# A change to a kernel

A Trainium2 kernel in Tile for eight cores. Each change is traced through the code before it is run; then its result is given, and at the end why.

## The inputs

From the reference program:

~~~python
kernel_name = 'mk_decoder_postln_d1_seqx_r8_105677'
~~~

The reference program's inputs, by name, type and shape, before any split over the cores:

~~~text
x: bfloat16 [32, 128, 128]
ctx_1024: bfloat16 [32, 128, 128]
L0_attn_wq: bfloat16 [16, 128, 8]
L0_attn_bq: bfloat16 [16, 1, 8]
L0_attn_wk: bfloat16 [16, 128, 8]
L0_attn_bk: bfloat16 [16, 1, 8]
L0_attn_wv: bfloat16 [16, 128, 8]
L0_attn_bv: bfloat16 [16, 1, 8]
L0_attn_wo: bfloat16 [128, 128]
L0_attn_bo: bfloat16 [128]
L0_xattn_Wk: bfloat16 [8, 8]
L0_xattn_Wq: bfloat16 [8, 8]
L0_xattn_Wv: bfloat16 [8, 8]
L0_xattn_Wo: bfloat16 [128, 128]
L0_ffn_W1: bfloat16 [512, 128]
L0_ffn_b1: bfloat16 [512]
L0_ffn_W2: bfloat16 [128, 512]
L0_ffn_b2: bfloat16 [128]
~~~

## The kernel

This version passes the check below.

~~~python
import numpy as np
import ml_dtypes
from concourse import mybir
import concourse.bass as bass
from concourse.libnrt import PhysicalAddress, get_dma_mask_from_physical, logical_to_physical_core_id
BF = mybir.dt.bfloat16
F32 = mybir.dt.float32
F16 = mybir.dt.float16
ACT = mybir.ActivationFunctionType
ALU = mybir.AluOpType
AX = mybir.AxisListType
SQ8 = float(1.0 / np.sqrt(8.0))
EPS = 1e-5
def input_shard_spec():
    s = ("core_a", "core_b", "hbm")
    return {"x": (s, None, None), "ctx_1024": (s, None, None)}
def _consts():
    p = np.arange(128)
    ident = np.eye(128, dtype=np.float32)
    blk = ((p[:, None] // 8) == (p[None, :] // 8)).astype(np.float32)
    mask4 = (((p[:, None] // 8) % 4) == np.arange(4)[None, :]).astype(np.float32)
    cb = np.concatenate([ident, blk], axis=1).astype(ml_dtypes.bfloat16)
    cf = np.concatenate([ident, mask4], axis=1).astype(np.float32)
    return cb, cf
def kernel(tc, ins, outs):
    nc = tc.nc
    x, ctx = ins["x"], ins["ctx_1024"]
    out = outs[0]
    cb_np, cf_np = _consts()
    cb_d = nc.inline_tensor(cb_np, name="cb_tab")
    cf_d = nc.inline_tensor(cf_np, name="cf_tab")
    from contextlib import ExitStack
    es = ExitStack()
    cst = es.enter_context(tc.sbuf_pool(name="cst", bufs=1))
    wk2 = es.enter_context(tc.sbuf_pool(name="wk2", bufs=2))
    wk4 = es.enter_context(tc.sbuf_pool(name="wk4", bufs=4))
    ps_s = es.enter_context(tc.psum_pool(name="ps_s", bufs=3))
    ps_m = es.enter_context(tc.psum_pool(name="ps_m", bufs=1))
    def T(shape, dt, name):
        return cst.tile(shape, dt, name=name)
    x_sb = T([128, 4, 128], BF, "x_sb")
    ctx_sb = T([128, 4, 128], BF, "ctx_sb")
    blk_sb = T([128, 128], BF, "blk_sb")
    idf_sb = T([128, 128], F32, "idf_sb")
    mask4 = T([128, 4], F32, "mask4")
    wq_sb = T([128, 16, 8], BF, "wq_sb")
    wk_sb = T([128, 16, 8], BF, "wk_sb")
    w16 = T([16, 2, 128, 8], BF, "w16")
    wv_sb = T([128, 16, 8], BF, "wv_sb")
    bv_sb = T([128, 128], BF, "bv_sb")
    wo_sb = T([128, 128], BF, "wo_sb")
    xwo_sb = T([128, 128], BF, "xwo_sb")
    xw8 = T([8, 3, 8], BF, "xw8")
    w1_sb = T([128, 4, 128], BF, "w1_sb")
    b1_sb = T([128, 4], BF, "b1_sb")
    w2_sb = T([128, 512], BF, "w2_sb")
    b2_sb = T([128, 128], BF, "b2_sb")
    rows = T([128, 3, 128], BF, "rows")
    E0 = T([128, 512], BF, "E0")
    idb_t = T([128, 128], BF, "idb")
    idb = idb_t[:]
    idf = idf_sb[:]
    blk = blk_sb[:]
    PE_, ACT_, DVE_, POOL_, SP_ = (mybir.EngineType.PE, mybir.EngineType.Activation, mybir.EngineType.DVE,
                                   mybir.EngineType.Pool, mybir.EngineType.SP)
    def psb(shape, dt, name):
        return ps_s.tile(shape, dt, name=name, tag="s")
    M = [ps_m.tile([128, 512], F32, name=f"M{i}") for i in range(2)]
    def bfv(i, lo, n):
        return M[i][:, lo:lo + n // 2].bitcast(BF)
    ms = tc.manual_schedule(engines={PE_, ACT_, DVE_})
    ms.__enter__()
    ms2 = tc.manual_schedule(engines={POOL_, SP_})
    ms2.__enter__()
    nc.vector.memset(rows[:], 0.0)
    xr = x[:, :, :].rearrange("b t d -> t b d")
    nc.sync.dma_start(x_sb[:, 0:1, :], xr[:, 0:1, :])
    nc.sync.dma_start(w16[:, 0], ins["L0_attn_wq"][:, :, :])
    nc.sync.dma_start(w16[:, 1], ins["L0_attn_wk"][:, :, :])
    for i, nm in enumerate(("L0_attn_bq", "L0_attn_bk")):
        nc.sync.dma_start(rows[0:1, i, :], ins[nm][:, :, :].rearrange("h o e -> o (h e)"))
    nc.sync.dma_start(x_sb[:, 1:4, :], xr[:, 1:4, :])
    nc.sync.dma_start(wv_sb[:], ins["L0_attn_wv"][:, :, :].rearrange("h d e -> d h e"))
    nc.sync.dma_start(bv_sb[:], ins["L0_attn_bv"][:, :, :].rearrange("h o e -> (h o e)").partition_broadcast(128))
    nc.sync.dma_start(wo_sb[:], ins["L0_attn_wo"][:, :])
    nc.sync.dma_start(rows[0:1, 2, :], ins["L0_attn_bo"][:].unsqueeze(0))
    nc.sync.dma_start(xw8[:, 0, :], ins["L0_xattn_Wk"][:, :])
    nc.sync.dma_start(xw8[:, 1, :], ins["L0_xattn_Wq"][:, :])
    nc.sync.dma_start(xw8[:, 2, :], ins["L0_xattn_Wv"][:, :])
    nc.sync.dma_start(ctx_sb[:], ctx[:, :, :].rearrange("b t d -> t b d"))
    nc.sync.dma_start(blk_sb[:], cb_d[:, 128:256])
    nc.sync.dma_start(xwo_sb[:], ins["L0_xattn_Wo"][:, :])
    nc.sync.dma_start(w1_sb[:], ins["L0_ffn_W1"][:, :].rearrange("(c p) d -> p c d", p=128))
    nc.sync.dma_start(w2_sb[:], ins["L0_ffn_W2"][:, :])
    nc.sync.dma_start(idf_sb[:], cf_d[:, 0:128])
    nc.sync.dma_start(b1_sb[:], ins["L0_ffn_b1"][:].rearrange("(c p) -> p c", p=128))
    nc.sync.dma_start(b2_sb[:], ins["L0_ffn_b2"][:].partition_broadcast(128))
    warm = T([128, 1], F32, "warm")
    nc.vector.memset(warm[:], 0.0)
    nc.vector.memset(E0[:], 0.0)
    nc.vector.memset(E0[0:1, 0:384], 1.0)
    wdump = T([128, 1], F32, "wdump")
    nc.scalar.activation(wdump[:], warm[:], ACT.Exp)
    nc.gpsimd.memset(idb, 0.0)
    nc.gpsimd.affine_select(out=idb, in_=idb, compare_op=ALU.not_equal, fill=1.0, base=0,
                            pattern=[[-1, 128]], channel_multiplier=1)
    nhalf = T([128, 4], F32, "nhalf")
    nc.gpsimd.memset(nhalf[:], -0.5)
    eps4 = T([128, 4], F32, "eps4")
    nc.gpsimd.memset(eps4[:], EPS)
    V9 = T([128, 4, 16, 9], BF, "V9")
    C9 = T([128, 4, 16, 9], BF, "C9")
    nc.gpsimd.memset(V9[:, :, :, 8:9], 1.0)
    nc.gpsimd.memset(C9[:, :, :, 8:9], 1.0)
    ally = [T([128, 8, 256], BF, f"ally{j}") for j in range(2)]
    r127 = T([2, 128], F32, "r127")
    nc.gpsimd.memset(r127[:], 1.0 / 127.0)
    neg = T([128, 512], F16, "neg")
    nc.gpsimd.memset(neg[:], -1536.0)
    c1536 = T([128, 1], F32, "c1536")
    nc.gpsimd.memset(c1536[:], 1536.0)
    c0255 = T([128, 2], F32, "c0255")
    nc.gpsimd.memset(c0255[:, 0:1], 0.0)
    nc.gpsimd.memset(c0255[:, 1:2], 255.0)
    wq2 = wq_sb[:].rearrange("p h e -> p (h e)")
    wk2_ = wk_sb[:].rearrange("p h e -> p (h e)")
    wv2 = wv_sb[:].rearrange("p h e -> p (h e)")
    xT = T([128, 512], BF, "xT")
    Qm = T([128, 4, 512], BF, "Qm")
    QT = T([128, 256], BF, "QT")
    KT = T([128, 512], BF, "KT")
    woT = T([128, 128], BF, "woT")
    uwq = psb([128, 8, 16], BF, "uwq")
    uwk = psb([128, 8, 16], BF, "uwk")
    uc = psb([128, 2, 512], F32, "uc")
    def filler(t, n, w=512):
        for _ in range(n):
            nc.tensor.matmul(t[:, 0:w], E0[:, 384:512], E0[:, 0:w], start=True, stop=True)
    filler(uc[:, 0, :], 2)
    b0 = slice(0, 128)
    b1 = slice(128, 256)
    b13 = slice(128, 512)
    nc.tensor.transpose(bfv(0, 0, 128), x_sb[:, 0, :], idb)
    for i, uw in enumerate((uwq, uwk)):
        for e in range(8):
            nc.tensor.transpose(uw[:, e, :], w16[:, i, :, e], idb[0:16, 0:16])
    filler(uc[:, 0, :], 1)
    ua = psb([128, 128], F32, "ua")
    ub = psb([128, 128], F32, "ub")
    nc.vector.tensor_reduce(mask4[:], idb.rearrange("p (g j e) -> p j g e", g=4, j=4), AX.XY, ALU.add)
    nc.vector.tensor_copy(xT[:, b0], bfv(0, 0, 128))
    nc.vector.tensor_copy(wq_sb[:], uwq[:].rearrange("d e h -> d h e"))
    nc.scalar.activation(wk_sb[:], uwk[:].rearrange("d e h -> d h e"), ACT.Copy)
    nc.tensor.matmul(ua[:], wq2, xT[:, b0], start=True, stop=False)
    nc.tensor.matmul(ua[:], rows[:, 0, :], E0[:, b0], start=False, stop=True)
    nc.tensor.matmul(ub[:], wk2_, xT[:, b0], start=True, stop=False)
    nc.tensor.matmul(ub[:], rows[:, 1, :], E0[:, b0], start=False, stop=True)
    def qmask(o, src):
        nc.vector.tensor_tensor(o, src.unsqueeze(1).to_broadcast([128, 4, 128]),
                                mask4[:].unsqueeze(2).to_broadcast([128, 4, 128]), ALU.mult)
    qmask(Qm[:, :, b0], ua[:])
    nc.scalar.activation(KT[:, b0], ub[:], ACT.Copy)
    for b in range(1, 4):
        nc.tensor.transpose(bfv(1, 0, 384)[:, 128 * (b - 1):128 * b], x_sb[:, b, :], idb)
    nc.vector.tensor_copy(xT[:, b13], bfv(1, 0, 384))
    KKm = T([128, 4, 512], BF, "KKm")
    x1 = T([128, 4, 128], BF, "x1")
    x1T = T([128, 4, 128], BF, "x1T")
    x2 = T([128, 4, 128], F32, "x2")
    stat = T([128, 2, 3], F32, "stat")
    wo2T = T([128, 128], BF, "wo2T")
    PT, units, On, OT, Ysb, rd, mv, rs = {}, {}, {}, {}, {}, {}, {}, {}
    def S(k):
        n, u = k // 2, k % 2
        t = units[k] = psb([128, 2, 4, 128], F32, "sc")
        bs = slice(128 * (n % 4), 128 * (n % 4) + 128)
        if n < 4:
            for g in (2 * u, 2 * u + 1):
                r = slice(32 * g, 32 * g + 32)
                nc.tensor.matmul(t[:, g % 2], KT[r, bs], Qm[r, :, bs], start=True, stop=True, tile_position=(32 * g, 0))
        else:
            for j in range(4):
                for g in (2 * u, 2 * u + 1):
                    r = slice(32 * g, 32 * g + 32)
                    nc.tensor.matmul(t[:, g % 2, j, :], KKm[r, j, bs], x1T[r, n - 4, :], start=True, stop=True,
                                     tile_position=(32 * g, 0))
    def Ex(k):
        n, u = k // 2, k % 2
        if u == 0:
            PT[n] = wk4.tile([128, 2, 8, 128], BF, name="PT", tag="PT")
        nc.scalar.activation(PT[n][:, u].rearrange("p h q -> p (h q)"),
                             units[k][:].rearrange("p a h q -> p (a h q)"), ACT.Exp, scale=SQ8)
    def AV(n, hs=range(16)):
        Vn = V9 if n < 4 else C9
        for h in hs:
            nc.tensor.matmul(M[0][:, 9 * h:9 * h + 9], PT[n][:, h // 8, h % 8, :], Vn[:, n % 4, h, :],
                             start=True, stop=True)
    O = M[0][:, 0:144].rearrange("p (h e) -> p h e", e=9)
    rdall = T([128, 8, 16], F32, "rdall")
    def recip(n):
        nc.vector.reciprocal(rdall[:, n, :], O[:, :, 8])
    def omul(n):
        On[n] = wk2.tile([128, 16, 8], BF, name="On", tag="On")
        nc.vector.tensor_tensor(On[n][:], O[:, :, 0:8], rdall[:, n, :].unsqueeze(2).to_broadcast([128, 16, 8]), ALU.mult)
    def OTt(n):
        nc.tensor.transpose(bfv(1, 320, 128), On[n][:].rearrange("p h e -> p (h e)"), idb)
    def OTc(n):
        OT[n] = wk2.tile([128, 128], BF, name="OT", tag="OT")
        nc.vector.tensor_copy(OT[n][:], bfv(1, 320, 128))
    def Yp(n):
        return M[1][:, 128 * (n % 2):128 * (n % 2) + 128]
    def WO(n):
        Y = Yp(n)
        if n < 4:
            nc.tensor.matmul(Y, E0[:, 0:128], rows[:, 2, :], start=True, stop=False)
            nc.tensor.matmul(Y, xT[:, 128 * n:128 * n + 128], idb, start=False, stop=False)
            nc.tensor.matmul(Y, OT[n][:], woT[:], start=False, stop=True)
        elif n < 7:
            nc.tensor.matmul(Y, OT[n][:], wo2T[:], start=True, stop=True)
        else:
            nc.tensor.matmul(Y, x1T[:, n - 4, :], idb, start=True, stop=False)
            nc.tensor.matmul(Y, OT[n][:], wo2T[:], start=False, stop=True)
    Yv = {}
    def yadd(n):
        if n == 7:
            Yv[n] = Yp(n)
        elif n < 4:
            Ysb[n] = wk2.tile([128, 128], F32, name="Ysb", tag="Ysb")
            nc.vector.tensor_copy(Ysb[n][:], Yp(n))
            Yv[n] = Ysb[n][:]
        else:
            Ysb[n] = wk2.tile([128, 128], F32, name="Ysb", tag="Ysb")
            nc.vector.tensor_tensor(Ysb[n][:], Yp(n), x1[:, n - 4, :], ALU.add)
            Yv[n] = Ysb[n][:]
    sts, ves, mms = {}, {}, {}
    def bns(n):
        sts[n] = wk2.tile([128, 6], F32, name="st", tag="st")
        nc.vector.bn_stats(sts[n][:], Yv[n])
    def bna(n):
        mv[n] = wk2.tile([128, 2], F32, name="mv", tag="mv")
        nc.vector.bn_aggr(mv[n][:], sts[n][:])
    def vep(n):
        rs[n] = wk2.tile([128, 1], F32, name="rs", tag="rs")
        ve = wk2.tile([128, 1], F32, name="ve", tag="ve")
        nc.vector.tensor_scalar(ve[:], mv[n][:, 1:2], EPS, None, ALU.add)
        nc.gpsimd.tensor_tensor(rs[n][:], ve[:], nhalf[:, 0:1], ALU.pow)
    def lnorm(n):
        if n < 4:
            nc.vector.tensor_scalar(x1[:, n, :], Yv[n], mv[n][:, 0:1], rs[n][:, 0:1], ALU.subtract, ALU.mult)
        else:
            eng = nc.gpsimd if n < 7 else nc.vector
            eng.tensor_scalar(x2[:, n - 4, :], Yv[n], mv[n][:, 0:1], rs[n][:, 0:1], ALU.subtract, ALU.mult)
    def mmx(n):
        mms[n] = wk2.tile([128, 2], F32, name="mm", tag="mm")
        nc.vector.tensor_reduce(mms[n][:, 0:1], Yv[n], AX.X, ALU.max)
        nc.vector.tensor_reduce(mms[n][:, 1:2], Yv[n], AX.X, ALU.min)
    def stt(n):
        nc.vector.tensor_scalar(stat[:, :, 2], mms[n][:], mv[n][:, 0:1], rs[n][:, 0:1], ALU.subtract, ALU.mult)
    def xTt(n):
        nc.tensor.transpose(bfv(1, 256, 128), x1[:, n, :], idb)
    def xTc(n):
        nc.vector.tensor_copy(x1T[:, n, :], bfv(1, 256, 128))
    def rest_qk():
        nc.tensor.matmul(M[1][:, 0:384], wk2_, xT[:, b13], start=True, stop=False)
        nc.tensor.matmul(M[1][:, 0:384], rows[:, 1, :], E0[:, 0:384], start=False, stop=True)
        nc.tensor.matmul(M[0][:, 0:384], wq2, xT[:, b13], start=True, stop=False)
        nc.tensor.matmul(M[0][:, 0:384], rows[:, 0, :], E0[:, 0:384], start=False, stop=True)
        nc.vector.tensor_copy(KT[:, b13], M[1][:, 0:384])
        qmask(Qm[:, :, b1], M[0][:, 0:128])
    def q_side():
        nc.vector.tensor_copy(QT[:], M[0][:, 128:384])
    def q_mask(b):
        for j in range(4):
            nc.gpsimd.tensor_scalar(Qm[:, j, 128 * b:128 * b + 128], QT[:, 128 * b - 256:128 * b - 128],
                                    mask4[:, j:j + 1], 0.0, ALU.mult, ALU.add)
    def v_side_pe():
        for b in range(4):
            nc.tensor.matmul(M[1][:, 128 * b:128 * b + 128], xT[:, 128 * b:128 * b + 128], wv2, start=True, stop=True)
    def v_side():
        nc.vector.tensor_tensor(V9[:, :, :, 0:8], M[1][:].rearrange("p (b h e) -> p b h e", b=4, e=8),
                                bv_sb[:].rearrange("p (h e) -> p h e", e=8).unsqueeze(1).to_broadcast([128, 4, 16, 8]),
                                ALU.add)
    def wo_side():
        nc.tensor.transpose(bfv(0, 0, 128), wo_sb[:], idb)
        nc.vector.tensor_copy(woT[:], bfv(0, 0, 128))
    cT = T([128, 512], BF, "cT")
    w8 = T([8, 3, 16, 8], BF, "w8")
    id8 = T([8, 16, 8], BF, "id8")
    BDM2 = T([128, 2, 128], BF, "BDM2")
    BDM, BDv = BDM2[:, 0, :], BDM2[:, 1, :]
    KKT = T([128, 512], BF, "KKT")
    xwoT = T([128, 128], BF, "xwoT")
    r2 = lambda ap: ap.rearrange("p h e -> p (h e)")
    bc = lambda ap, n: ap.unsqueeze(1).to_broadcast([8, n, 8])
    def c_side_pool():
        nc.gpsimd.tensor_copy(id8[:], bc(idb[0:8, 0:8], 16))
        for i in range(3):
            nc.gpsimd.tensor_copy(w8[:, i], bc(xw8[:, i, :], 16))
    def c9_pool():
        for b in range(4):
            nc.gpsimd.tensor_copy(C9[:, b, :, 0:8], ctx_sb[:, b, :].rearrange("p (h e) -> p h e", e=8))
    def c_side():
        cu = psb([128, 2, 512], F32, "cu")
        cub = cu[:, 0, 0:256].bitcast(BF)
        for b in range(4):
            nc.tensor.transpose(cub[:, 128 * b:128 * b + 128], ctx_sb[:, b, :], idb)
        nc.tensor.matmul(cu[:, 0, 256:384], r2(w8[:, 0]), r2(w8[:, 1]), start=True, stop=True)
        nc.tensor.matmul(cu[:, 0, 384:512], r2(id8[:]), r2(w8[:, 2]), start=True, stop=True)
        nc.vector.tensor_tensor(BDM2[:], cu[:, 0, 256:512].rearrange("p (i c) -> p i c", i=2),
                                blk.unsqueeze(1).to_broadcast([128, 2, 128]), ALU.mult)
        nc.vector.tensor_copy(cT[:], cub)
        return cu
    def KK(cu):
        nc.tensor.matmul(cu[:, 1, :], BDM, cT[:], start=True, stop=True)
    def KKc(cu):
        nc.vector.tensor_copy(KKT[:], cu[:, 1, :])
    def KKmask(eng, c, j):
        if eng is nc.vector:
            eng.tensor_scalar(KKm[:, j, c], KKT[:, c], mask4[:, j:j + 1], None, ALU.mult)
        else:
            eng.tensor_scalar(KKm[:, j, c], KKT[:, c], mask4[:, j:j + 1], 0.0, ALU.mult, ALU.add)
    def xwo_1():
        nc.tensor.transpose(bfv(0, 256, 128), xwo_sb[:], idb)
        nc.vector.tensor_copy(xwoT[:], bfv(0, 256, 128))
    def xwo_2():
        nc.tensor.matmul(M[0][:, 384:512], BDv, xwoT[:], start=True, stop=True)
        nc.vector.tensor_copy(wo2T[:], M[0][:, 384:512])
    wm = T([128, 2], F32, "wm")
    wmm = T([2, 1], F32, "wmm")
    wmd = T([2, 2], F32, "wmd")
    sw = T([128, 2], F32, "sw")
    isw = T([128, 2], F32, "isw")
    b1f = T([128, 4], F32, "b1f")
    wsrc = (w1_sb[:].rearrange("p c d -> p (c d)"), w2_sb[:])
    wqa = [T([128, 512], F16, f"wqa{i}") for i in range(2)]
    wqT = [T([128, 4, 128], BF, f"wqT{i}") for i in range(2)]
    def wq_max(i):
        nc.vector.tensor_reduce(wm[:, i:i + 1], wsrc[i], AX.X, ALU.max, apply_absolute_value=True)
    idf2 = T([128, 2, 128], F32, "idf2")
    def idf2_pool():
        for i in range(2):
            nc.gpsimd.tensor_scalar(idf2[:, i, :], idf, (1.0 - 2.0 * i) / 255.0, 0.0, ALU.mult, ALU.add)
    def wq_s1():
        nc.tensor.transpose(M[0][0:2, 384:512], wm[:], idf)
        nc.vector.tensor_reduce(wmm[:], M[0][0:2, 384:512], AX.X, ALU.max)
        nc.vector.tensor_scalar(wmd[:], idf[0:2, 0:2], wmm[:, 0:1], None, ALU.mult)
    def wq_s2():
        nc.tensor.matmul(M[0][:, 256:258], r127[:], wmd[:], start=True, stop=True)
        nc.vector.tensor_scalar(sw[:], M[0][:, 256:258], 1e-8, None, ALU.max)
        nc.vector.reciprocal(isw[:], sw[:])
    def b1cast():
        nc.vector.tensor_copy(b1f[:], b1_sb[:])
    V_, P_ = nc.vector, nc.gpsimd
    lo_h, hi_h, all_h = slice(0, 256), slice(256, 512), slice(0, 512)
    S(0)
    S(1)
    rest_qk()
    c_side_pool()
    for n in range(0, 8):
        Ex(2 * n)
        Ex(2 * n + 1)
        pa, pb, pc = n - 1, n - 2, n - 3
        A, B, C = pa >= 0, pb >= 0, 0 <= pc < 4
        if C:
            xTt(pc)
            xTc(pc)
        if n == 0:
            v_side_pe()
            q_side()
            q_mask(2)
            q_mask(3)
        if n == 1:
            cu = c_side()
        if n < 3:
            S(2 * n + 2)
        if A:
            AV(pa)
        if 3 <= n < 7:
            S(2 * n + 2)
        if n == 0:
            v_side()
            wo_side()
        if n == 1:
            KK(cu)
        if B:
            yadd(pb)
            bns(pb)
        if A:
            recip(pa)
        if B:
            bna(pb)
        if A:
            omul(pa)
        if B:
            vep(pb)
        if n == 1:
            KKc(cu)
            c9_pool()
            KKmask(P_, lo_h, 0)
            KKmask(P_, lo_h, 1)
        if n == 2:
            KKmask(V_, all_h, 2)
            KKmask(P_, hi_h, 0)
            KKmask(P_, hi_h, 1)
        if n < 7:
            S(2 * n + 3)
        if n == 7:
            wq_s2()
            x2T_ps = psb([128, 2, 512], F32, "x2T_ps")
            def mmr(i, lo, hi):
                nc.vector.tensor_reduce(stat[:, 0, i:i + 1], x2T_ps[:, 0, lo:hi], AX.X, ALU.max)
                nc.vector.tensor_reduce(stat[:, 1, i:i + 1], x2T_ps[:, 0, lo:hi], AX.X, ALU.min)
            wT_ps = x2T_ps[:, 1, :].bitcast(BF).rearrange("p (i c d) -> p i c d", i=2, c=4)
            def x2t(b):
                nc.tensor.transpose(x2T_ps[:, 0, 128 * b:128 * b + 128], x2[:, b, :], idf)
            for i, src in ((0, w1_sb[:].rearrange("p c d -> p (c d)")), (1, w2_sb[:])):
                for c in range(4):
                    nc.tensor.transpose(wT_ps[:, i, c, :], src[:, 128 * c:128 * c + 128], idb)
        if A:
            OTt(pa)
            OTc(pa)
        if A:
            WO(pa)
        if n == 2:
            KKmask(V_, all_h, 3)
        if B:
            lnorm(pb)
        if n == 3:
            idf2_pool()
            xwo_1()
            xwo_2()
        if n == 4:
            wq_max(0)
            b1cast()
            nc.gpsimd.memset(ally[0][:].bitcast(F32), 0.0)
        if n == 5:
            wq_max(1)
            nc.gpsimd.memset(ally[1][:].bitcast(F32), 0.0)
        if n == 6:
            wq_s1()
        if n == 7:
            AV(7, range(8))
            x2t(0)
            mmr(0, 0, 128)
    def wq_a(i):
        nc.scalar.activation(wqa[i][:], wT_ps[:, i].rearrange("p c d -> p (c d)"), ACT.Identity, bias=c1536[:, 0:1],
                             scale=isw[:, i:i + 1])
    def wq_b(i):
        nc.vector.tensor_scalar(wqa[i][:], wqa[i][:], 1536.0 + 127.0, 1536.0 - 127.0, ALU.min, ALU.max)
    def wq_c(i):
        nc.vector.tensor_scalar(wqT[i][:].rearrange("p c d -> p (c d)"), wqa[i][:], -1536.0, None, ALU.add)
    wq_a(0)
    wq_a(1)
    gd = T([128, 1], F32, "gd")
    nc.scalar.activation(gd[:], warm[:], ACT.Gelu)
    AV(7, range(8, 16))
    yadd(6)
    bns(6)
    recip(7)
    bna(6)
    omul(7)
    vep(6)
    OTt(7)
    x2t(1)
    lnorm(6)
    OTc(7)
    WO(7)
    wq_b(0)
    wq_c(0)
    yadd(7)
    bns(7)
    bna(7)
    vep(7)
    mmx(7)
    w1T, w2T = wqT
    hps = [None] * 4
    hus = [psb([128, 2, 512], F32, "h_ps") for _ in range(2)]
    def hneg(c):
        hps[c] = hus[c // 2][:, c % 2, :]
        nc.tensor.matmul(hps[c], w1T[:, c, :], neg[:], start=True, stop=False)
    filler(hus[0][:, 0, :], 2)
    x2t(2)
    mmr(1, 128, 384)
    stt(7)
    hneg(0)
    hneg(1)
    ms2.__exit__(None, None, None)
    def xsend(mine, k):
        n = mine.shape[2]
        every = T([128, 8, 2 * n], F32, f"gevery{k}")
        with tc.collective(replica_groups=[list(range(8))], shared_outs=[every[:]], sems=1) as cc:
            inc = cc.remote_dma_broadcast_einops(every[:], mine.rearrange("p i j -> p (i j)"), remote_sem=cc.sems[0],
                                                 repeat="R p f -> S p R f")
            cc.wait_inc(cc.sems[0], inc, acquire=[every[:]])
        return every
    def scal1(every, k):
        er = T([128, 2], F32, f"er{k}")
        ev = every[:].rearrange("p r (i j) -> p i r j", i=2)
        nc.vector.tensor_reduce(er[:, 0:1], ev[:, 0], AX.XY, ALU.max)
        nc.vector.tensor_reduce(er[:, 1:2], ev[:, 1], AX.XY, ALU.min)
        g_ps = M[0][:, 0:256].rearrange("p (i q) -> p i q", i=2)
        for i in range(2):
            nc.tensor.matmul(g_ps[:, i, :], er[:, i:i + 1].to_broadcast([128, 128]), idf2[:, i, :], start=True, stop=True)
        g = T([128, 2], F32, f"g{k}")
        nc.vector.tensor_reduce(g[:], g_ps, AX.X, ALU.max)
        s = T([128, 1], F32, f"s{k}")
        nc.vector.tensor_scalar(s[:], g[:, 0:1], g[:, 1:2], 1e-8, ALU.add, ALU.max)
        inv = T([128, 1], F32, f"inv{k}")
        nc.vector.reciprocal(inv[:], s[:])
        return g, s, inv
    def scal_z(g, inv, k):
        z = T([128, 1], F32, f"z{k}")
        nc.vector.tensor_scalar(z[:], g[:, 1:2], inv[:, 0:1], -255.0, ALU.mult, ALU.mult)
        return z
    def scal_l(z, k):
        l16 = T([128, 1], F16, f"l16{k}")
        nc.vector.tensor_scalar(l16[:], z[:], -255.0, 1536.0, ALU.max, ALU.add)
        return l16
    def scal_lo(l16, k):
        lo = T([128, 2], F32, f"lo{k}")
        nc.vector.scalar_tensor_tensor(lo[:], l16[:].to_broadcast([128, 2]), 1536.0, c0255[:], ALU.min, ALU.add)
        return lo
    def scal3(s, k):
        sx = T([128, 1], F32, f"sx{k}")
        nc.vector.tensor_scalar(sx[:], s[:], sw[:, k:k + 1], None, ALU.mult)
        return sx
    every1 = xsend(stat[:], 0)
    lnorm(7)
    x2t(3)
    xs = T([128, 4, 4, 32], F32, "xs")
    xsf = xs[:].rearrange("p t b q -> p (t b q)")
    nc.scalar.activation(xs[:].rearrange("p t b q -> p b q t"),
                         x2T_ps[:, 0, :].rearrange("p (b q t) -> p b q t", b=4, t=4), ACT.Copy)
    wq_b(1)
    wq_c(1)
    hneg(2)
    hneg(3)
    g, s_, inv = scal1(every1, 0)
    xa = T([128, 512], F16, "xa")
    xq = T([128, 512], F16, "xq")
    nc.scalar.activation(xa[:, 256:512], xsf[:, 256:512], ACT.Identity, bias=c1536[:, 0:1], scale=inv[:, 0:1])
    z = scal_z(g, inv, 0)
    nc.vector.tensor_scalar(xa[:, 0:256], xsf[:, 0:256], inv[:, 0:1], 1536.0, ALU.mult, ALU.add)
    l16 = scal_l(z, 0)
    sx = scal3(s_, 0)
    lo = scal_lo(l16, 0)
    for i in range(2):
        nc.vector.tensor_scalar(xq[:, 256 * i:256 * i + 256], xa[:, 256 * i:256 * i + 256], lo[:, 0:1], lo[:, 1:2], ALU.max, ALU.min)
    h = T([128, 4, 512], BF, "h")
    junk = T([128, 8, 512], BF, "junk")
    hm = T([128, 2, 4], F32, "hm")
    for c in range(4):
        nc.tensor.matmul(hps[c], w1T[:, c, :], xq[:], start=False, stop=True)
    for c in range(4):
        nc.scalar.activation(h[:, c, :], hps[c], ACT.Gelu, bias=b1f[:, c:c + 1], scale=sx[:, 0:1])
        nc.vector.tensor_scalar(junk[:, 2 * c, :], h[:, c, :], 1.0, -3e38, ALU.mult, ALU.max, accum_out=hm[:, 0, c:c + 1])
        nc.vector.tensor_scalar(junk[:, 2 * c + 1, :], h[:, c, :], 1.0, 3e38, ALU.mult, ALU.min, accum_out=hm[:, 1, c:c + 1])
    gs = T([128, 1], F32, "gs")
    nc.scalar.activation(gs[:], c1536[:], ACT.Sqrt)
    xp_ps = psb([128, 4, 128], F32, "xp_ps")
    for t in range(4):
        nc.tensor.transpose(xp_ps[:, t, :], xsf[:, 128 * t:128 * t + 128], idf)
    ops = [psb([128, 2, 128], F32, "o_ps") for _ in range(2)]
    def o_neg(j):
        for c in range(4):
            nc.tensor.matmul(ops[j][:], neg[:, 0:128], w2T[:, c, :].unsqueeze(1).to_broadcast([128, 2, 128]),
                             start=(c == 0), stop=False)
    o_neg(0)
    filler(M[1], 2)
    every2 = xsend(hm[:], 1)
    x2b = T([128, 4, 128], F32, "x2b")
    nc.vector.tensor_tensor(x2b[:], xp_ps[:], b2_sb[:].unsqueeze(1).to_broadcast([128, 4, 128]), ALU.add)
    o_neg(1)
    filler(M[1], 1)
    g, s_, inv = scal1(every2, 1)
    ha = T([128, 4, 512], F16, "ha")
    hq = T([128, 4, 512], F16, "hq")
    for p_ in range(2):
        nc.scalar.activation(ha[:, 2 * p_:2 * p_ + 2, 256:512], h[:, 2 * p_:2 * p_ + 2, 256:512], ACT.Identity,
                             bias=c1536[:, 0:1], scale=inv[:, 0:1])
    z = scal_z(g, inv, 1)
    nc.vector.tensor_scalar(ha[:, 0:2, 0:256], h[:, 0:2, 0:256], inv[:, 0:1], 1536.0, ALU.mult, ALU.add)
    l16 = scal_l(z, 1)
    nc.vector.tensor_scalar(ha[:, 2:4, 0:256], h[:, 2:4, 0:256], inv[:, 0:1], 1536.0, ALU.mult, ALU.add)
    lo = scal_lo(l16, 1)
    sx = scal3(s_, 1)
    y = [T([128, 2, 128], BF, f"y{j}") for j in range(2)]
    for j in range(2):
        cs = slice(256 * j, 256 * j + 256)
        if j == 0:
            nc.vector.tensor_scalar(hq[:, :, cs], ha[:, :, cs], lo[:, 0:1], lo[:, 1:2], ALU.max, ALU.min)
        else:
            for p_ in range(2):
                nc.vector.tensor_scalar(hq[:, 2 * p_:2 * p_ + 2, cs], ha[:, 2 * p_:2 * p_ + 2, cs], lo[:, 0:1], lo[:, 1:2],
                                        ALU.max, ALU.min)
        for i in range(2):
            t = 2 * j + i
            for c in range(4):
                nc.tensor.matmul(ops[j][:, i, :], hq[:, c, 128 * t:128 * t + 128], w2T[:, c, :], start=False, stop=(c == 3 and i == 1))
    eps1 = eps4[:, 0:1]
    pre = T([128, 4, 128], F32, "pre")
    mv3 = T([128, 4, 2], F32, "mv3")
    sd3 = T([128, 4], F32, "sd3")
    rs3 = T([128, 4], F32, "rs3")
    nb3 = T([128, 4], F32, "nb3")
    st3 = [wk4.tile([128, 6], F32, name="st3", tag="st3") for _ in range(4)]
    def ln3_pre(j):
        for t in (2 * j, 2 * j + 1):
            nc.vector.scalar_tensor_tensor(pre[:, t, :], ops[j][:, t % 2, :], sx[:, 0:1], x2b[:, t, :], ALU.mult, ALU.add)
    def ln3_st(j):
        for t in (2 * j, 2 * j + 1):
            nc.vector.bn_stats(st3[t][:], pre[:, t, :])
        for t in (2 * j, 2 * j + 1):
            nc.vector.bn_aggr(mv3[:, t, :], st3[t][:])
        nc.scalar.activation(sd3[:, 2 * j:2 * j + 2], mv3[:, 2 * j:2 * j + 2, 1], ACT.Sqrt, bias=eps1)
    def ln3_y(j):
        p = slice(2 * j, 2 * j + 2)
        nc.vector.reciprocal(rs3[:, p], sd3[:, p])
        nc.vector.scalar_tensor_tensor(nb3[:, p], mv3[:, p, 0], -1.0, rs3[:, p], ALU.mult, ALU.mult)
        t = 2 * j
        nc.vector.tensor_scalar(y[j][:, 0, :], pre[:, t, :], mv3[:, t, 0:1], rs3[:, t:t + 1], ALU.subtract, ALU.mult)
        t += 1
        nc.scalar.activation(y[j][:, 1, :], pre[:, t, :], ACT.Identity, bias=nb3[:, t:t + 1], scale=rs3[:, t:t + 1])
    ln3_pre(0)
    ln3_st(0)
    ln3_pre(1)
    ln3_y(0)
    ln3_st(1)
    ln3_y(1)
    orr = out[:, :, :].rearrange("(r b) q d -> r (b q d)", r=8).rearrange("r (p t d) -> p r (t d)", p=128, t=4)
    with tc.collective(replica_groups=[list(range(8))], shared_outs=[a[:] for a in ally], sems=2) as cc:
        for j in range(2):
            for arm in tc.SwitchCoreId([POOL_], n=128):
                r = arm.logical % 8
                phys = [logical_to_physical_core_id(arm.logical - r + i, 0) for i in range(8)]
                root = PhysicalAddress.from_phys(phys[0])
                masks = [get_dma_mask_from_physical(p, phys[0]) for p in phys]
                if r == 0:
                    if j == 0:
                        cc.wait_entry_barrier(synchronizes=[a[:] for a in ally])
                    cc.wait_inc(cc.sems[j], sum(m.bit_count() for m in masks[1:]), acquire=[ally[j][:]])
                else:
                    cc.remote_dma(ally[j][:, r, :], y[j][:].rearrange("p i d -> p (i d)"), remote_sem=cc.sems[j],
                                  pid=root.pnc, routing_id=root.rid, dma_engine_mask=masks[r])
    with tc.manual_schedule(engines={SP_}):
        for j in range(2):
            nc.sync.dma_start(orr[:, 0, 256 * j:256 * j + 256], y[j][:].rearrange("p i d -> p (i d)"))
            nc.sync.dma_start(orr[:, 1:8, 256 * j:256 * j + 256], ally[j][:, 1:8, :])
    ms.__exit__(None, None, None)
    es.close()
~~~

## The check

Each version is built for the chip and then run in the instruction-level simulator with its race detector on. The run must end, and the outputs must be finite and agree with the reference within bounds. A version can fail by a data race, a semaphore race, a deadlock, NaN or inf, wrong values, a read of memory that it has not written, or a refusal by the build. The simulator fills memory that was never written with NaN and refuses most reads of bytes that still belong to an earlier tile. Tile gives a tile its slot at its first write; tiles of one tag take their slots in the order in which the code first writes them, while other ready work may be reordered; a deadlock over slots is found when the kernel is built. The race detector takes semaphore waits and drains, with what follows from them, as order. Queue order serves between TensorE's matmuls and transposes, except in the row-tile case below; on another engine it does not order a compute instruction's write after an earlier compute instruction's read, whatever the distance. It also counts as data races, when nothing orders them, two engines on one PSUM bank and 32-partition quadrant, reads included; two matmuls from different row tiles of one tiling mode into one bank and quadrant; and two Pool instructions in which different Q7 cores both read or both write the same 16 partitions, the cores being counted from each operand's start partition. A wait on an engine's compute instruction covers its earlier compute instructions. Most reads of SBUF or PSUM bytes last written under another tensor's name are refused, padding included.

## Change 1, to the kernel above

~~~diff
--- before.py
+++ after.py
@@ -144,7 +144,6 @@
     for i, uw in enumerate((uwq, uwk)):
         for e in range(8):
             nc.tensor.transpose(uw[:, e, :], w16[:, i, :, e], idb[0:16, 0:16])
-    filler(uc[:, 0, :], 1)
     ua = psb([128, 128], F32, "ua")
     ub = psb([128, 128], F32, "ub")
     nc.vector.tensor_reduce(mask4[:], idb.rearrange("p (g j e) -> p j g e", g=4, j=4), AX.XY, ALU.add)
@@ -162,7 +161,7 @@
     nc.scalar.activation(KT[:, b0], ub[:], ACT.Copy)
     for b in range(1, 4):
         nc.tensor.transpose(bfv(1, 0, 384)[:, 128 * (b - 1):128 * b], x_sb[:, b, :], idb)
-    nc.vector.tensor_copy(xT[:, b13], bfv(1, 0, 384))
+    nc.scalar.activation(xT[:, b13], bfv(1, 0, 384), ACT.Copy)
     KKm = T([128, 4, 512], BF, "KKm")
     x1 = T([128, 4, 128], BF, "x1")
     x1T = T([128, 4, 128], BF, "x1T")
@@ -260,19 +259,19 @@
         nc.tensor.transpose(bfv(1, 256, 128), x1[:, n, :], idb)
     def xTc(n):
         nc.vector.tensor_copy(x1T[:, n, :], bfv(1, 256, 128))
-    def rest_qk():
-        nc.tensor.matmul(M[1][:, 0:384], wk2_, xT[:, b13], start=True, stop=False)
-        nc.tensor.matmul(M[1][:, 0:384], rows[:, 1, :], E0[:, 0:384], start=False, stop=True)
-        nc.tensor.matmul(M[0][:, 0:384], wq2, xT[:, b13], start=True, stop=False)
-        nc.tensor.matmul(M[0][:, 0:384], rows[:, 0, :], E0[:, 0:384], start=False, stop=True)
-        nc.vector.tensor_copy(KT[:, b13], M[1][:, 0:384])
-        qmask(Qm[:, :, b1], M[0][:, 0:128])
+    def qk(w, bank, i, lo, hi):
+        xs_ = xT[:, 128 + lo:128 + hi]
+        nc.tensor.matmul(bank[:, lo:hi], w, xs_, start=True, stop=False)
+        nc.tensor.matmul(bank[:, lo:hi], rows[:, i, :], E0[:, lo:hi], start=False, stop=True)
     def q_side():
         nc.vector.tensor_copy(QT[:], M[0][:, 128:384])
     def q_mask(b):
         for j in range(4):
-            nc.gpsimd.tensor_scalar(Qm[:, j, 128 * b:128 * b + 128], QT[:, 128 * b - 256:128 * b - 128],
-                                    mask4[:, j:j + 1], 0.0, ALU.mult, ALU.add)
+            o, i_ = Qm[:, j, 128 * b:128 * b + 128], QT[:, 128 * b - 256:128 * b - 128]
+            if b == 2 and j >= 2:
+                nc.vector.tensor_scalar(o, i_, mask4[:, j:j + 1], None, ALU.mult)
+            else:
+                nc.gpsimd.tensor_scalar(o, i_, mask4[:, j:j + 1], 0.0, ALU.mult, ALU.add)
     def v_side_pe():
         for b in range(4):
             nc.tensor.matmul(M[1][:, 128 * b:128 * b + 128], xT[:, 128 * b:128 * b + 128], wv2, start=True, stop=True)
@@ -319,12 +318,13 @@
             eng.tensor_scalar(KKm[:, j, c], KKT[:, c], mask4[:, j:j + 1], None, ALU.mult)
         else:
             eng.tensor_scalar(KKm[:, j, c], KKT[:, c], mask4[:, j:j + 1], 0.0, ALU.mult, ALU.add)
-    def xwo_1():
-        nc.tensor.transpose(bfv(0, 256, 128), xwo_sb[:], idb)
-        nc.vector.tensor_copy(xwoT[:], bfv(0, 256, 128))
-    def xwo_2():
-        nc.tensor.matmul(M[0][:, 384:512], BDv, xwoT[:], start=True, stop=True)
-        nc.vector.tensor_copy(wo2T[:], M[0][:, 384:512])
+    def xwo_1(cu):
+        o = cu[:, 0, 256:320].bitcast(BF)
+        nc.tensor.transpose(o, xwo_sb[:], idb)
+        nc.vector.tensor_copy(xwoT[:], o)
+    def xwo_2(cu):
+        nc.tensor.matmul(cu[:, 0, 384:512], BDv, xwoT[:], start=True, stop=True)
+        nc.vector.tensor_copy(wo2T[:], cu[:, 0, 384:512])
     wm = T([128, 2], F32, "wm")
     wmm = T([2, 1], F32, "wmm")
     wmd = T([2, 2], F32, "wmd")
@@ -334,27 +334,35 @@
     wsrc = (w1_sb[:].rearrange("p c d -> p (c d)"), w2_sb[:])
     wqa = [T([128, 512], F16, f"wqa{i}") for i in range(2)]
     wqT = [T([128, 4, 128], BF, f"wqT{i}") for i in range(2)]
-    def wq_max(i):
-        nc.vector.tensor_reduce(wm[:, i:i + 1], wsrc[i], AX.X, ALU.max, apply_absolute_value=True)
+    wm4 = T([128, 2, 2], F32, "wm4")
+    def wq_max(i, k):
+        nc.vector.tensor_reduce(wm4[:, i, k:k + 1], wsrc[i][:, 256 * k:256 * k + 256], AX.X, ALU.max,
+                                apply_absolute_value=True)
     idf2 = T([128, 2, 128], F32, "idf2")
     def idf2_pool():
         for i in range(2):
             nc.gpsimd.tensor_scalar(idf2[:, i, :], idf, (1.0 - 2.0 * i) / 255.0, 0.0, ALU.mult, ALU.add)
-    def wq_s1():
-        nc.tensor.transpose(M[0][0:2, 384:512], wm[:], idf)
-        nc.vector.tensor_reduce(wmm[:], M[0][0:2, 384:512], AX.X, ALU.max)
+    def wq_s1(bank):
+        nc.vector.tensor_reduce(wm[:], wm4[:], AX.X, ALU.max)
+        nc.tensor.transpose(bank[0:2, 0:128], wm[:], idf)
+        nc.vector.tensor_reduce(wmm[:], bank[0:2, 0:128], AX.X, ALU.max)
         nc.vector.tensor_scalar(wmd[:], idf[0:2, 0:2], wmm[:, 0:1], None, ALU.mult)
-    def wq_s2():
-        nc.tensor.matmul(M[0][:, 256:258], r127[:], wmd[:], start=True, stop=True)
-        nc.vector.tensor_scalar(sw[:], M[0][:, 256:258], 1e-8, None, ALU.max)
+    def wq_s2(bank):
+        nc.tensor.matmul(bank[:, 128:130], r127[:], wmd[:], start=True, stop=True)
+        nc.vector.tensor_scalar(sw[:], bank[:, 128:130], 1e-8, None, ALU.max)
         nc.vector.reciprocal(isw[:], sw[:])
     def b1cast():
         nc.vector.tensor_copy(b1f[:], b1_sb[:])
     V_, P_ = nc.vector, nc.gpsimd
     lo_h, hi_h, all_h = slice(0, 256), slice(256, 512), slice(0, 512)
     S(0)
+    qk(wk2_, M[1], 1, 0, 128)
+    qk(wq2, M[0], 0, 0, 128)
     S(1)
-    rest_qk()
+    qk(wk2_, M[1], 1, 128, 384)
+    nc.vector.tensor_copy(KT[:, b1], M[1][:, 0:128])
+    qmask(Qm[:, :, b1], M[0][:, 0:128])
+    nc.vector.tensor_copy(KT[:, 256:512], M[1][:, 128:384])
     c_side_pool()
     for n in range(0, 8):
         Ex(2 * n)
@@ -364,37 +372,45 @@
         if C:
             xTt(pc)
             xTc(pc)
+        if n < 2:
+            S(2 * n + 2)
         if n == 0:
-            v_side_pe()
+            qk(wq2, M[0], 0, 128, 384)
             q_side()
             q_mask(2)
             q_mask(3)
+            v_side_pe()
+            v_side()
+            wo_side()
+        if A:
+            AV(pa)
         if n == 1:
             cu = c_side()
-        if n < 3:
+        if 2 <= n < 7:
             S(2 * n + 2)
-        if A:
-            AV(pa)
-        if 3 <= n < 7:
-            S(2 * n + 2)
-        if n == 0:
-            v_side()
-            wo_side()
-        if n == 1:
-            KK(cu)
         if B:
             yadd(pb)
             bns(pb)
-        if A:
+        if A and n != 2:
             recip(pa)
         if B:
             bna(pb)
-        if A:
+        if A and n != 2:
             omul(pa)
         if B:
             vep(pb)
+        if n == 2:
+            recip(pa)
+            omul(pa)
+        if 3 <= n < 7:
+            wq_max((n - 3) // 2, (n - 3) % 2)
+        if n < 7:
+            S(2 * n + 3)
         if n == 1:
+            KK(cu)
             KKc(cu)
+            xwo_1(cu)
+            xwo_2(cu)
             c9_pool()
             KKmask(P_, lo_h, 0)
             KKmask(P_, lo_h, 1)
@@ -402,10 +418,7 @@
             KKmask(V_, all_h, 2)
             KKmask(P_, hi_h, 0)
             KKmask(P_, hi_h, 1)
-        if n < 7:
-            S(2 * n + 3)
         if n == 7:
-            wq_s2()
             x2T_ps = psb([128, 2, 512], F32, "x2T_ps")
             def mmr(i, lo, hi):
                 nc.vector.tensor_reduce(stat[:, 0, i:i + 1], x2T_ps[:, 0, lo:hi], AX.X, ALU.max)
@@ -413,13 +426,13 @@
             wT_ps = x2T_ps[:, 1, :].bitcast(BF).rearrange("p (i c d) -> p i c d", i=2, c=4)
             def x2t(b):
                 nc.tensor.transpose(x2T_ps[:, 0, 128 * b:128 * b + 128], x2[:, b, :], idf)
+            wq_s1(x2T_ps[:, 0])
             for i, src in ((0, w1_sb[:].rearrange("p c d -> p (c d)")), (1, w2_sb[:])):
                 for c in range(4):
                     nc.tensor.transpose(wT_ps[:, i, c, :], src[:, 128 * c:128 * c + 128], idb)
         if A:
             OTt(pa)
             OTc(pa)
-        if A:
             WO(pa)
         if n == 2:
             KKmask(V_, all_h, 3)
@@ -427,21 +440,13 @@
             lnorm(pb)
         if n == 3:
             idf2_pool()
-            xwo_1()
-            xwo_2()
         if n == 4:
-            wq_max(0)
             b1cast()
             nc.gpsimd.memset(ally[0][:].bitcast(F32), 0.0)
         if n == 5:
-            wq_max(1)
             nc.gpsimd.memset(ally[1][:].bitcast(F32), 0.0)
-        if n == 6:
-            wq_s1()
         if n == 7:
             AV(7, range(8))
-            x2t(0)
-            mmr(0, 0, 128)
     def wq_a(i):
         nc.scalar.activation(wqa[i][:], wT_ps[:, i].rearrange("p c d -> p (c d)"), ACT.Identity, bias=c1536[:, 0:1],
                              scale=isw[:, i:i + 1])
@@ -449,24 +454,25 @@
         nc.vector.tensor_scalar(wqa[i][:], wqa[i][:], 1536.0 + 127.0, 1536.0 - 127.0, ALU.min, ALU.max)
     def wq_c(i):
         nc.vector.tensor_scalar(wqT[i][:].rearrange("p c d -> p (c d)"), wqa[i][:], -1536.0, None, ALU.add)
+    AV(7, range(8, 16))
+    wq_s2(x2T_ps[:, 0])
     wq_a(0)
     wq_a(1)
     gd = T([128, 1], F32, "gd")
     nc.scalar.activation(gd[:], warm[:], ACT.Gelu)
-    AV(7, range(8, 16))
     yadd(6)
     bns(6)
     recip(7)
     bna(6)
     omul(7)
     vep(6)
+    x2t(0)
     OTt(7)
     x2t(1)
     lnorm(6)
     OTc(7)
     WO(7)
-    wq_b(0)
-    wq_c(0)
+    mmr(0, 0, 256)
     yadd(7)
     bns(7)
     bna(7)
@@ -478,12 +484,11 @@
     def hneg(c):
         hps[c] = hus[c // 2][:, c % 2, :]
         nc.tensor.matmul(hps[c], w1T[:, c, :], neg[:], start=True, stop=False)
+    filler(hus[0][:, 0, :], 3)
+    x2t(2)
+    mmr(1, 256, 384)
+    stt(7)
     filler(hus[0][:, 0, :], 2)
-    x2t(2)
-    mmr(1, 128, 384)
-    stt(7)
-    hneg(0)
-    hneg(1)
     ms2.__exit__(None, None, None)
     def xsend(mine, k):
         n = mine.shape[2]
@@ -531,11 +536,16 @@
     xsf = xs[:].rearrange("p t b q -> p (t b q)")
     nc.scalar.activation(xs[:].rearrange("p t b q -> p b q t"),
                          x2T_ps[:, 0, :].rearrange("p (b q t) -> p b q t", b=4, t=4), ACT.Copy)
+    wq_b(0)
+    wq_c(0)
+    hneg(0)
+    hneg(1)
     wq_b(1)
     wq_c(1)
+    g, s_, inv = scal1(every1, 0)
     hneg(2)
     hneg(3)
-    g, s_, inv = scal1(every1, 0)
+    filler(M[1], 1)
     xa = T([128, 512], F16, "xa")
     xq = T([128, 512], F16, "xq")
     nc.scalar.activation(xa[:, 256:512], xsf[:, 256:512], ACT.Identity, bias=c1536[:, 0:1], scale=inv[:, 0:1])
~~~

### Trace

**Step 1. Hunks in order.**
- The third filler on `uc` goes.
- `xT[:, b13]` is copied out of `bfv(1, 0, 384)` (M[1]) by ScalarE, not VectorE.
- `rest_qk` becomes `qk(w, bank, i, lo, hi)`. `q_mask(2)` sends j=2,3 to VectorE.
- `xwo_1/2` move from M[0] to bank 0 of `cu`.
- `wq_max` is split in halves into a new `wm4`. `wq_s1/2` work in a passed bank.
- Prologue: the qk pieces are interleaved with S(0), S(1).
- Loop: new places for S, AV, c_side, v_side, recip/omul at n=2, wq_max, KK, xwo and wq_s1. The n=7 `x2t(0)` and `mmr(0, 0, 128)` leave.
- Tail: AV(7, 8..15), wq_s2, x2t(0), `mmr(0, 0, 256)`, `mmr(1, 256, 384)`, fillers, `hneg` and `scal1` are reordered, and `filler(M[1], 1)` is added.

**Step 2. Start of the kernel and tag "s".** Three slots of two banks (4 KiB) plus M[0] and M[1] make eight banks, unchanged. First writes run uc, uwq, uwk, ua, ub, S0, S1, S2. Does losing the `uc` filler leave a read without a writer? Nothing reads `uc`, and it is simply free sooner. ua takes uc's slot, ub and S0 follow the weight copies, S1 follows `qmask` of ua and S2 follows the KT copy of ub. All these readers stand earlier in their queues.

**Step 3. The ScalarE copy.** The source is PSUM read as bf16 and the destination is SBUF. The Trainium skill's PSUM page allows ScalarE reads of any dtype at element alignment. ScalarE has done `KT[:, b0]` by then, which needs only ub. The three transposes on PE come after the ub matmuls. No cycle forms, and `qk` waits for xT by data.

**Step 4. `qk` by numbers.** K, first call: M[1] columns 0:128 from xT[128:256]. Second call: columns 128:384 from xT[256:512]. Q does the same in M[0]. Bias slices E0[0:128] and E0[128:384] lie inside the ones at 0:384; row 1 is bk and row 0 is bq, matching the calls.

Does the second `start=True` spoil the first group? As the PSUM page of the Trainium skill says, it clears bits over the whole bank but not data, and the first group has already received both matmuls. Columns 0:128 keep their sums.

Reads: KT[128:256] from 0:128, Qm b1 from M[0] 0:128, KT[256:512] from 128:384, widths 128, 128, 256. The second Q call at n=0 touches M[0] after `qmask` was issued; the same-bank tracking puts a wait between the engines. `q_side` reads 128:384 after it.

**Step 5. Trip n=0.** S(2) needs KT b1 and Qm b1, both issued before the loop. q_mask(2): QT[0:128] to Qm[256:384], j=0,1 on Pool and j=2,3 on VectorE with a [128,1] F32 scalar from mask4. These are disjoint bytes and all start at partition 0. q_mask(3) takes QT[128:256]. `v_side_pe` overwrites M[1] after both KT copies. `wo_side` overwrites M[0] after the QT copy. S(3) takes S0's slot, freed by Ex(0).

**Step 6. Trip n=1 and the longer life of `cu`.** First writes: S4, cu, S5. S4 needs a slot released by Ex(0..1), cu the one of S2 (Ex(2)), S5 that of S3 (Ex(3)); both Ex were issued at the top of the trip. Could `cu`, now held through `xwo_2`, starve a later S in a circle? PE runs S(5), KK, the xwo transpose, the xwo matmul. VectorE runs BDM2, cT, recip(0), omul(0), KKc, xwoT copy, wo2T copy. Each waits on an earlier item only; the next tile in need is S6 or S7 at n=2, behind all of these on PE. No circle.

Inside bank 0, `cu[:, 0, 256:320].bitcast(BF)` is 128 bf16, an even and aligned run, so the transpose's paired words land properly. BDM2 read 256:512 earlier. Columns 384:512 then hold the BDv product, copied to `wo2T`. First use of `wo2T` is WO(4), at n=5. `BDv` and `xwo_sb` have writers.

**Step 7. Trips n=2 to n=6.** At n=2, recip(1) and omul(1) come after vep(0); AV(1) is already issued, and AV(2) at n=3 waits for omul(1). OTt(1) still comes after omul(1). S(8) at n=3 reads KKm columns 0:128 for all four j: Pool wrote j=0,1 (lo) at n=1, VectorE j=2,3 at n=2. x1T[0] comes from xTc(0) at the top of n=3.

wq_max indices: n=3 (0,0), n=4 (0,1), n=5 (1,0), n=6 (1,1). Every element of the [128,2,2] `wm4` is written; the reduction over X gives `wm` [128,2].

**Step 8. Trip n=7.** x2T_ps takes a slot freed by an Ex already issued (S13's). `wq_s1` transposes [128,2] F32 to `bank[0:2, 0:128]`; VectorE reads it into wmm, then wmd. The eight weight transposes go to bank 1. `x2t` and `mmr` are defined here and used only afterwards.

**Step 9. After the loop.** `wq_s2` writes columns 128:130 of the same bank, with `r127` [2,128] against wmd [2,2]; sw and isw follow, and only then `wq_a`, which reads isw. Does x2t(0) or x2t(1) destroy scratch before it is read? x2t(0) covers 0:128, last read for wmm; x2t(1) covers 128:256, last read for `sw`. Both reads are issued earlier, and the one-tensor bank tracking orders PE behind VectorE. That wait also separates the K=2 matmul from the K=128 transposes, so no row-tile question remains.

Coverage of `stat`: index 0 takes 0:256 (b0, b1), index 1 takes 256:384 (b2), index 2 is stt for b3. Complete, with x2t(0), x2t(1) before the first reduction and x2t(2) before the second. x2[:, 0] and x2[:, 1] come from lnorm(4) and lnorm(5).

**Step 10. Hidden-layer banks.** Five fillers hit hus[0][:, 0] before `hneg(0)`, whose `start=True` overwrites them. From each hneg to its `xq` matmul no other start lands in that bank: each c owns one. wq_c(0) precedes hneg(0), and wq_c(1) precedes hneg(2). hus[1] is first written at hneg(2), still ahead of xp_ps in tag order, with S14/S15's slots free.

**Step 11. `filler(M[1], 1)`.** Yv[7] lives in M[1][:, 128:256]. Is it read later than this filler? bns(7), mmx(7) and `lnorm(7)` are all issued before, the last right after `xsend`; the write waits for them. scal1 uses M[0], whose O was last read by omul(7). PE meets scal1 before hneg(2); scal1's VectorE part depends on the exchange, not on hneg.

**Step 12. Weighing.** No step leaves a fault. The riskiest new access is the scratch in x2T_ps bank 0, closed by `nc.vector.tensor_scalar(sw[:], bank[:, 128:130], ...)` being issued before `x2t(0)` and tracked on the bank. Next is the longer `cu`, closed by the wo2T copy preceding any tile that needs its slot. The forecast is that the version passes; the remaining doubt lies with slot handling that the printed lines do not show.

Verdict before the run: it passes the check (chance of passing: 88 in 100).

### Result

The version passed the check.

## Why change 1 passed

A near version read memory that it had not written, or went out of bounds:

~~~text
concourse.bass_interp.WorkerFailure: Worker process crashed during simulation: 1 (exit code 1), 2 (exit code 1), 3 (exit code 1), 4 (exit code 1), 5 (exit code 1), 6 (exit code 1), 7 (exit code 1), 8 (exit code 1)
Worker 1 raised RuntimeError: Attempt to read data for sbuf tensor isw_246 (id: 60) accessed memory that's uninitialized
(The other workers' errors are in this exception's `raised`, and on stderr.)
~~~

From that version to this one:

~~~diff
--- before.py
+++ after.py
@@ -455,10 +455,10 @@
     def wq_c(i):
         nc.vector.tensor_scalar(wqT[i][:].rearrange("p c d -> p (c d)"), wqa[i][:], -1536.0, None, ALU.add)
+    AV(7, range(8, 16))
+    wq_s2(x2T_ps[:, 0])
     wq_a(0)
     wq_a(1)
     gd = T([128, 1], F32, "gd")
     nc.scalar.activation(gd[:], warm[:], ACT.Gelu)
-    AV(7, range(8, 16))
-    wq_s2(x2T_ps[:, 0])
     yadd(6)
     bns(6)
~~~

The easiest place to break was the scale `isw`. In the passing kernel `wq_s2()` ran inside the loop at n=7, well before `wq_a(0)`. The change moves it to the tail as `wq_s2(x2T_ps[:, 0])`, and the only writer of `isw` is its line `nc.vector.reciprocal(isw[:], sw[:])`. The reader is `scale=isw[:, i:i + 1]` in `wq_a`.

Dependencies come from the code's order of accesses: a read waits for the writes that stand before it. Here `wq_s2` stands before `wq_a(0)`, so ScalarE waits for the reciprocal.

The near version has `wq_a(0)` and `wq_a(1)` first and `wq_s2` after `nc.scalar.activation(gd[:], warm[:], ACT.Gelu)`. No write of `isw` precedes the read, so nothing makes it wait, and the simulator reports `isw_246` as "uninitialized". Only that placement, with `AV(7, range(8, 16))`, differs.

The scratch in bank 0 of `x2T_ps` holds too: the VectorE reads that produce `wmm` and `sw` stand before `x2t(0)` and `x2t(1)` overwrite columns 0:256.

On a chip. No chip run of this version is shown, and a pass in the simulator leaves that open.

The trace in hindsight. The forecast was right. Step 9 decided it with "sw and isw follow, and only then `wq_a`, which reads isw", the very order the near version lacks. Step 12 ranked the bank scratch as riskiest, a sound risk but not the one the near run shows.

Step 2 recounts correctly. The tag's order is uc, uwq, uwk, ua, ub, S0, so with three slots and ua in uc's, ub and S0 take those of uwq and uwk, freed by the VectorE copy to `wq_sb` and the ScalarE copy to `wk_sb`; both are weight copies. "S1 follows `qmask` of ua" and "S2 follows the KT copy of ub" hold too. Step 12's doubt about slot handling is settled by the pass.

To carry over. When a helper that produces a scale is moved out of a loop into the tail, check that its call still stands before the first call that reads that scale, since in Tile a read placed ahead of its only writer waits for nothing.
